# A change to a kernel

A Trainium2 kernel in raw Bass. Each change is traced through the code before it is run; then its result is given, and at the end why.

## The inputs

From the reference program:

~~~python
kernel_name = 'mk_vit_tower_d1_tok_img768_r4_33c351'
~~~

The reference program's inputs, by name, type and shape:

~~~text
x: float32 [16, 3, 96, 96]
L0_tok_g1: float32 [768]
L0_tok_Wp: float32 [768, 192]
L0_tok_bp: float32 [192]
L0_tok_g2: float32 [192]
L0_attn_w_qkv: float32 [192, 576]
L0_attn_w_out: float32 [192, 192]
L0_ffn_moe0_W1: float32 [192, 768]
L0_ffn_moe0_b1: float32 [768]
L0_ffn_moe0_W2: float32 [768, 192]
L0_ffn_moe0_b2: float32 [192]
L0_ffn_A1_W: float32 [5, 192, 768]
L0_ffn_A1_b: float32 [5, 768]
L0_ffn_A2_W: float32 [5, 768, 192]
L0_ffn_A2_b: float32 [5, 192]
L0_ffn_G_W: float32 [6, 192, 2]
L0_ffn_mids: int32 [64]
~~~

## The kernel

This version passes the check below. Parts that the changes do not touch are left out, as marked.

~~~python
from contextlib import ExitStack
import concourse.bass as bass
from concourse import mybir
F32, F32R = mybir.dt.float32, mybir.dt.float32r
ALU = mybir.AluOpType
ACT = mybir.ActivationFunctionType
AX = mybir.AxisListType
B, C, IMG, PATCH = 16, 3, 96, 16
G = IMG // PATCH
N = G * G
NCLS = 6
T = NCLS * B
NTOK = B * N
P = 128
TN = (0, 6, 14, 22, 30, N)
NT = len(TN) - 1
ROWS = tuple((TN[t + 1] - TN[t]) * B for t in range(NT))
PD = C * PATCH * PATCH
KT = PD // 128
E = 192
EH = E // 2
HEADS, D = 12, 16
SLOTS = 3
HALF = SLOTS * D
HPAD = 64
QR = HPAD + HALF
SP = SLOTS * N
SC = 2 * N
PR = HPAD + N
F = 768
M = F // 128
NE = 5
NU_E = 3
PPAD = 64
RING = 3
W1_STEPS = 6
UNIT = 2
NU = B // UNIT
CHUNK = 8
EPS_RMS, EPS_LN = 1e-4, 1e-5
GROUPS1 = ((0, 2), (2, 4), (4, 5))
GROUPS2 = ((0, 1), (1, 3), (3, 5))
XT_BANK, R1_BANK, EMB_BANK = (0, 1), 2, (3, 4, 5, 6, 7)
LN1_BANK, QK_BANK = (0, 1), (2, 3, 4, 5, 6, 7)
S_BANK, PV_BANK, KP_BANK, PT_BANK = (0, 1), (2, 3), (4, 5), (6, 7)
WO_BANK, LN2_BANK, GATE_BANK = (0, 1, 4, 5, 3), (6, 7), 4
HU_BANK, HV_BANK = (2, 3), (0, 1)
F1_BANK, YU_BANK, YV_BANK, YP_BANK, F2_BANK = (5, 4), 6, 7, 0, (2, 3)
WARM_BANK, WARM_UP, WARM_NORM = 2, 19, 5
def vit_tower(nc: bass.Bass, x, g1, wp, bp, g2, w_qkv, w_out, moe_w1, moe_b1, moe_w2, moe_b2,
              a1_w, a1_b, a2_w, a2_b, g_w, out):
    with ExitStack() as ctx:
        def sb(name, shape, dtype=F32):
            return ctx.enter_context(nc.sbuf_tensor(name, shape, dtype))
        def sem(name):
            return ctx.enter_context(nc.semaphore(name))
        bank = [ctx.enter_context(nc.psum_tensor(f"bank{i}", [128, 512], F32)) for i in range(8)]
# ... lines 58 to 75 left out
        slot_mask = sb("slot_mask", [QR, SLOTS])
        x_buf = sb("x_buf", [128, C * PATCH * IMG])
        x_sb = x_buf[0:B * G, :].rearrange("p (c f) -> p c f", c=C)
        xr_buf = sb("xr_buf", [128, C * G * PATCH * PATCH])
        x_r = xr_buf[0:B * G, :].rearrange("p (c w f) -> p c w f", c=C, w=G)
        xT_buf = sb("xT_buf", [128, KT * NTOK])
        xT = xT_buf[:].rearrange("p (k n) -> p k n", k=KT)
        squares = sb("squares", [T, PATCH, PATCH])
        h1 = xr_buf[:, 2 * B * SP:2 * B * SP + NT * E].rearrange("p (t e) -> p t e", t=NT)
        ss3 = sb("ss3", [T, C, G])
        ss = sb("ss", [T, G])
# ... lines 87 to 114 left out
        h1b = y
        xn2 = z
        x2T = sb("x2T", [EH + 1, 2, T])
        x2_hi, x2_lo = (sb(name, [EH + 1, 2, NTOK - T], F32R) for name in ("x2_hi", "x2_lo"))
# ... lines 119 to 124 left out
        yu_sb = y_sq
        x2P = sb("x2P", [EH + 1, 2, 2, PPAD])
        hc = sb("hc", [T, 2, E])
        lg6 = sb("lg6", [T, 2, NCLS])
        lg = sb("lg", [T, 2])
        gs = sb("gs", [T, 8])
        ge = sb("ge", [T, 2])
        gp = sb("gp", [T, 2])
        gk = sb("gk", [T, 2])
        gm = sb("gm", [T, 2])
        gn = sb("gn", [T, 2])
        cls_part = sb("cls_part", [T, E])
        res = xn
        x_in = [sem(f"x_in{c}") for c in range(C)]
        wp_in, vec_in, wqk_in, wo_in, w1_in, a1_in, gw_in, w2_in, a2_in = (
            sem(n) for n in ("wp_in", "vec_in", "wqk_in", "wo_in", "w1_in", "a1_in", "gw_in", "w2_in", "a2_in"))
        out_done = sem("out_done")
        consts, wpg_ready, r1_ready, z_ready, r2_ready, rs_ready, h0_ready, p_ready, h1b_ready, w1_high, \
            w1_split, pool_step = (
            sem(n) for n in ("consts", "wpg_ready", "r1_ready", "z_ready", "r2_ready", "rs_ready", "h0_ready", "p_ready", "h1b_ready", "w1_high", "w1_split",
                             "pool_step"))
        xt_ps, r1_ps, emb_ps, ln1_ps, qk_ps, s_ps, kp_ps, pt_ps, pv_ps, wo_ps, ln2_ps, gate_ps, hu_ps, hv_ps, \
            huT_ps, hvT_ps, f1_ps, yu_ps, yv_ps, yp_ps, f2_ps = (
                sem(n) for n in ("xt_ps", "r1_ps", "emb_ps", "ln1_ps", "qk_ps", "s_ps", "kp_ps", "pt_ps", "pv_ps",
                                 "wo_ps", "ln2_ps", "gate_ps", "hu_ps", "hv_ps", "huT_ps", "hvT_ps", "f1_ps",
                                 "yu_ps", "yv_ps", "yp_ps", "f2_ps"))
        masks, xr_ready, xt_ready, diag_ready, ms1_ready, y_ready, eps_ready, stat_ready, mv_ready, ve_ready, xn_ready, q_ready, kd_ready, max_ready, \
            sub_ready, sum_ready, inv_ready, ov_ready, h1_ready, xn2_ready, x2l_ready, gate_step, hc_ready, eT_ready, \
            yu_ready, part_ready, res_ready = (
                sem(n) for n in ("masks", "xr_ready", "xt_ready", "diag_ready", "ms1_ready", "y_ready", "eps_ready", "stat_ready",
                                 "mv_ready", "ve_ready", "xn_ready", "q_ready", "kd_ready", "max_ready", "sub_ready", "sum_ready",
                                 "inv_ready", "ov_ready", "h1_ready", "xn2_ready", "x2l_ready", "gate_step", "hc_ready",
                                 "eT_ready", "yu_ready", "part_ready", "res_ready"))
        ss_ready, ms2_ready, xnT_ready, k_ready, e_ready, pT_ready, kp_ready, oa_ready, x2T_ready, x2P_ready, x2h_ready, \
            ge_ready, hu_ready, hv_ready, h_ready = (
                sem(n) for n in ("ss_ready", "ms2_ready", "xnT_ready", "k_ready", "e_ready", "pT_ready", "kp_ready",
                                 "oa_ready", "x2T_ready", "x2P_ready", "x2h_ready", "ge_ready", "hu_ready", "hv_ready", "h_ready"))
        block = ctx.enter_context(nc.Block())
        @block.sync
        def _(sp):
            x_rows = x.rearrange("b c (h p) w -> c b h (p w)", p=PATCH)
            w_rows = wp.rearrange("(q p c) e -> p q (c e)", q=2, c=C)
            sp.dma_start(x_sb[:, 0, :], x_rows[0]).then_inc(x_in[0], 16)
            sp.dma_start(wp_g[:].rearrange("p (q c) e -> p q (c e)", q=2), w_rows).then_inc(wp_in, 16)
            sp.dma_start(g1_sb[:].rearrange("p (q c) -> p q c", q=2),
                         g1.rearrange("(q p c) -> p q c", q=2, c=C)).then_inc(wp_in, 16)
            for c in range(1, C):
                sp.dma_start(x_sb[:, c, :], x_rows[c]).then_inc(x_in[c], 16)
            for vec, dst in ((bp, bp_bc), (g2, g2_bc), (moe_b2, b2_bc)):
                sp.dma_start(dst[:], vec.rearrange("(o e) -> o e", o=1).broadcast_to([P, E])).then_inc(vec_in, 16)
            for k in range(2):
                sp.dma_start(wqk[:, k, :, 0:HALF], w_qkv[k * EH:(k + 1) * EH, 0:2 * E]
                             .rearrange("r (g f) -> r g f", f=HALF)).then_inc(wqk_in, 16)
            sp.wait_ge(xr_ready, C)
            sp.wait_ge(ss_ready, C * G + 1)
            sp.dma_start(w1[0:EH, :, :], moe_w1.rearrange("(k r) f -> r k f", k=2)).then_inc(w1_in, 16)
            sp.dma_start(w1[EH:EH + 1, 0, :], moe_b1.rearrange("(o f) -> o f", o=1)).then_inc(w1_in, 16)
            wo_rows = w_out.rearrange("(p g s d) e -> s p g d e", p=2, g=2, s=SLOTS)
            for s in range(SLOTS):
                for p in range(2):
                    sp.dma_start(wo[2 * D * s:2 * D * (s + 1), p, :], wo_rows[s, p]).then_inc(wo_in, 16)
            for k in range(2):
                sp.dma_start(gw[:, k, :, :], g_w[:, k * EH:(k + 1) * EH, :].rearrange("i r g -> r i g")) \
                    .then_inc(gw_in, 16)
            a1_rows = a1_w.rearrange("a (k r) f -> a r k f", k=2)
            for a in range(NE):
                sp.dma_start(a1[0:EH, a, :, :], a1_rows[a]).then_inc(a1_in, 16)
            sp.dma_start(a1[EH:EH + 1, :, 0, :], a1_b.rearrange("(o a) f -> o a f", o=1)).then_inc(a1_in, 16)
            for u in range(NU_E):
                rows = slice(2 * B * u, 2 * B * (u + 1))
                sp.dma_start(b2u[rows, :], a2_b[u:u + 1, :].broadcast_to([2 * B, E])).then_inc(a2_in, 16)
                for v in range(2):
                    rows = slice(B * (2 * u + v), B * (2 * u + v + 1))
                    sp.dma_start(b2v[rows, :], a2_b[3 + v:4 + v, :].broadcast_to([B, E])).then_inc(a2_in, 16)
            a2_rows = a2_w.rearrange("a (m r) e -> a r m e", m=M)
            for a in range(NE):
                sp.dma_start(a2[:, a, :, :], a2_rows[a]).then_inc(a2_in, 16)
            sp.dma_start(w2[:], moe_w2.rearrange("(m r) e -> r m e", m=M)).then_inc(w2_in, 16)
            out_rows = out.rearrange("b n e -> n b e")
            for t in range(NT):
                sp.wait_ge(res_ready, t + 1)
                sp.dma_start(out_rows[TN[t]:TN[t + 1]], res[0:ROWS[t], t, :]).then_inc(out_done, 16)
            sp.wait_ge(out_done, 16 * NT)
        @block.gpsimd
        def _(pool):
# ... lines 210 to 213 left out
            pool.wait_ge(wp_in, 32)
            for kt in range(KT):
                k = (kt % 2) * C + kt // 2
                nc.gpsimd.tensor_tensor(wp_g[:, k, :], wp_g[:, k, :], g1_sb[:, k:k + 1].broadcast_to([128, E]),
                                        ALU.mult).then_inc(wpg_ready, 1)
# ... lines 219 to 226 left out
            def scaled(t):
                pool.wait_ge(y_ready, t + 1)
                nc.gpsimd.tensor_tensor(z[0:ROWS[t], t, :], y[0:ROWS[t], t, :], g2_bc[0:ROWS[t], :],
                                        ALU.mult).then_inc(z_ready, 1)
            def inverse_std(w, group, n):
                pool.wait_ge(ve_ready, n)
                cols = slice(*group)
                nc.gpsimd.tensor_tensor(rs[:, w, cols], ve[:, w, cols], neg_half[:, 0:group[1] - group[0]],
                                        ALU.pow).then_inc(rs_ready, 1)
            pool.wait_ge(vec_in, 48)
# ... lines 237 to 254 left out
            def split_w1(i):
                for k in range(2):
                    rows, cols = slice(0, EH + 1 - k), slice(i * F // W1_STEPS, (i + 1) * F // W1_STEPS)
                    nc.gpsimd.tensor_tensor(w1_lo[rows, k, cols], w1[rows, k, cols], w1_hi[rows, k, cols],
                                            ALU.subtract).then_inc(w1_split, 1)
            pool.wait_ge(w1_high, 2)
            for u in range(NU):
# ... lines 262 to 267 left out
                if u < W1_STEPS:
                    split_w1(u)
            for i, group in enumerate(GROUPS2):
                inverse_std(1, group, len(GROUPS1) + i + 1)
            pool.wait_ge(h1_ready, NT)
            for t in range(1, NT):
                nc.gpsimd.tensor_tensor(h1b[0:ROWS[t], t, :], h1[0:ROWS[t], t, :], b2_bc[0:ROWS[t], :],
                                        ALU.add).then_inc(h1b_ready, 1)
        @block.tensor
        def _(pe):
            pe.wait_ge(consts, 1)
            def keep_warm(n):
                for _ in range(n):
                    nc.tensor.transpose(bank[WARM_BANK][:, 0:128], ident[:], ident[:])
            keep_warm(WARM_UP)
            def transpose_patches(kt):
                c, q = kt // 2, kt % 2
                if q == 0:
                    pe.wait_ge(xr_ready, c + 1)
                for half in range(2):
                    f = 2 * kt + half
                    if f >= 2:
                        pe.wait_ge(xt_ready, f - 1)
                    for w in range(3):
                        last = nc.tensor.transpose(bank[XT_BANK[f % 2]][:, w * T:(w + 1) * T], x_r[:, c, 3 * half + w, q * 128:(q + 1) * 128],
                                                   ident[0:T, 0:T])
                    last.then_inc(xt_ps, 1)
            def embed(kt, t):
                return nc.tensor.matmul(bank[EMB_BANK[t]][0:ROWS[t], 0:E], xT[:, kt, TN[t] * B:TN[t + 1] * B],
                                        wp_g[:, (kt % 2) * C + kt // 2, :], start=(kt == 0), stop=(kt == KT - 1))
            def embed_all(kt):
                pe.wait_ge(xt_ready, 2 * kt + 2)
                pe.wait_ge(wpg_ready, kt + 1)
                for t in range(NT):
                    embed(kt, t)
            transpose_patches(0)
            transpose_patches(1)
            for kt in range(KT - 3):
                embed_all(kt)
                transpose_patches(kt + 2)
            pe.wait_ge(diag_ready, 2)
            pe.wait_ge(consts, 3)
# ... lines 310 to 323 left out
                embed(KT - 2, t)
                embed(KT - 1, t).then_inc(emb_ps, 1)
            pe.wait_ge(ms1_ready, 1)
            keep_warm(WARM_NORM)
            for t in range(NT):
                pe.wait_ge(xn_ready, t + 1)
                if t >= 2:
                    pe.wait_ge(xnT_ready, t - 1)
                for k in range(2):
                    last = nc.tensor.transpose(bank[LN1_BANK[t % 2]][0:EH, k * ROWS[t]:(k + 1) * ROWS[t]],
                                               xn[0:ROWS[t], t, k * EH:(k + 1) * EH], ident[0:ROWS[t], 0:ROWS[t]])
                last.then_inc(ln1_ps, 1)
                if t % 2:
                    keep_warm(WARM_NORM)
            def project(ch):
                for s in range(4):
                    o = 4 * ch + s
                    if o >= len(QK_BANK):
                        pe.wait_ge(q_ready, o - len(QK_BANK) + 1)
                    for k in range(2):
                        last = nc.tensor.matmul(
                            bank[QK_BANK[o % len(QK_BANK)]][0:QR, 0:CHUNK * N],
                            wqk[:, k, 2 * s:2 * s + 2, :].rearrange("r g f -> r (g f)")[:, 0:QR],
                            xnT[:, k, ch * CHUNK:(ch + 1) * CHUNK, :].rearrange("r b n -> r (b n)"),
                            start=(k == 0), stop=(k == 1))
                    last.then_inc(qk_ps, 1)
            pe.wait_ge(xnT_ready, NT)
            pe.wait_ge(wqk_in, 32)
            pe.wait_ge(consts, 6)
            def scores(u):
                ch = u * UNIT // CHUNK
                pe.wait_ge(q_ready, 2 * (ch + 1))
                pe.wait_ge(k_ready, 3 * (ch + 1))
                pe.wait_ge(kd_ready, ch + 1)
                if u >= 2:
                    pe.wait_ge(sub_ready, u - 1)
                for i in range(UNIT):
                    for p in range(2):
                        n = 2 * i + p
                        last = nc.tensor.matmul(bank[S_BANK[u % 2]][0:SP, n * SC:(n + 1) * SC],
                                                q_bd[:, p, u * UNIT + i, :, :].rearrange("r s n -> r (s n)"),
                                                k_bd[:, p, u * UNIT + i, :, 0:N], start=True, stop=True)
                last.then_inc(s_ps, 1)
            def keys(u):
                pe.wait_ge(k_ready, 3 * (u * UNIT // CHUNK + 1))
                pe.wait_ge(kd_ready, u * UNIT // CHUNK + 1)
                if u >= 2:
                    pe.wait_ge(kp_ready, 2 * (u - 1))
                for i in range(UNIT):
                    for p in range(2):
                        n = 2 * i + p
                        last = nc.tensor.transpose(
                            bank[KP_BANK[u % 2]][0:PR, n * QR:(n + 1) * QR],
                            k_bd[:, p, u * UNIT + i, :, :].rearrange("r g j -> r (g j)")[:, 0:PR], ident[0:QR, 0:QR])
                last.then_inc(kp_ps, 1)
            def probs(u):
                pe.wait_ge(p_ready, u + 1)
                if u == 0:
                    pe.wait_ge(q_ready, 4)
                if u >= 2:
                    pe.wait_ge(pT_ready, u - 1)
                for n in range(2 * UNIT):
                    last = nc.tensor.transpose(
                        bank[PT_BANK[u % 2]][0:PR, n * SP:(n + 1) * SP],
                        p_sb[:, u % RING, 2 * n:2 * n + 2, :].rearrange("r g j -> r (g j)")[:, 0:PR], ident[0:SP, 0:SP])
                last.then_inc(pt_ps, 1)
            def values(u):
                pe.wait_ge(pT_ready, u + 1)
                pe.wait_ge(kp_ready, 2 * (u + 1))
                if u == 0:
                    pe.wait_ge(k_ready, 6)
                    pe.wait_ge(kd_ready, 2)
                if u >= 2:
                    pe.wait_ge(ov_ready, u - 1)
                    pe.wait_ge(oa_ready, 2 * (u - 1))
                for n in range(2 * UNIT):
                    last = nc.tensor.matmul(bank[PV_BANK[u % 2]][0:EH, n * SP:(n + 1) * SP],
                                            kp[:, u % 2, n].rearrange("r s g d -> r (s g d)"),
                                            pT[:, u % 2, n, :], start=True, stop=True)
                last.then_inc(pv_ps, 1)
            project(0)
            scores(0)
            scores(1)
            keys(0)
            project(1)
            scores(2)
            probs(0)
            for u in range(NU):
                if u + 1 < NU:
                    probs(u + 1)
                if u + RING < NU:
                    scores(u + RING)
                if u + 1 < NU:
                    keys(u + 1)
                values(u)
            pe.wait_ge(ov_ready, NU)
            pe.wait_ge(oa_ready, 2 * NU)
            pe.wait_ge(wo_in, 96)
            for t in range(NT):
                for p in range(2):
                    last = nc.tensor.matmul(bank[WO_BANK[t]][0:ROWS[t], 0:E],
                                            oT[:, p, TN[t]:TN[t + 1], :].rearrange("r n b -> r (n b)"),
                                            wo[:, p, :], start=(p == 0), stop=(p == 1))
                last.then_inc(wo_ps, 1)
            def transpose_ln2(t):
                pe.wait_ge(xn2_ready, t + 1)
                if t == 2:
                    pe.wait_ge(x2P_ready, 2)
                if t >= 3:
                    pe.wait_ge(x2l_ready, t - 2)
                for k in range(2):
                    last = nc.tensor.transpose(bank[LN2_BANK[t % 2]][0:EH, k * ROWS[t]:(k + 1) * ROWS[t]],
                                               xn2[0:ROWS[t], t, k * EH:(k + 1) * EH], ident[0:ROWS[t], 0:ROWS[t]])
                last.then_inc(ln2_ps, 1)
            HALVES = (slice(0, 512), slice(512, F))
            def hidden_u(j):
                cols = HALVES[j]
                for k in range(2):
                    rows = EH + 1 - k
                    for u in range(NU_E):
                        tok = slice(2 * B * u, 2 * B * (u + 1))
                        last = nc.tensor.matmul(bank[HU_BANK[j]][tok, 0:cols.stop - cols.start], x2T[0:rows, k, tok],
                                                a1[0:rows, u, k, cols], start=(k == 0), stop=(k == 1))
                last.then_inc(hu_ps, 1)
            def hidden_v(j):
                cols = HALVES[j]
                for k in range(2):
                    rows = EH + 1 - k
                    for v in range(2):
                        last = nc.tensor.matmul(
                            bank[HV_BANK[j]][PPAD * v:PPAD * (v + 1), 0:cols.stop - cols.start],
                            x2P[0:rows, k, v, :], a1[0:rows, 3 + v, k, cols], start=(k == 0), stop=(k == 1))
                last.then_inc(hv_ps, 1)
            def transpose_hidden(src, rows, banks, done):
                for j in range(2):
                    for i in range(3):
                        m = 3 * j + i
                        last = nc.tensor.transpose(bank[banks[j]][:, i * rows:(i + 1) * rows],
                                                   src[0:rows, m * 128:(m + 1) * 128], ident[0:rows, 0:rows])
                    last.then_inc(done, 1)
            def patch_hidden(m):
                if m >= 2:
                    pe.wait_ge(h_ready, m - 1)
                cols = slice(m * 128, (m + 1) * 128)
                n = 0
                for k in range(2):
                    rows = EH + 1 - k
                    for w, x2 in ((w1_hi, x2_hi), (w1_hi, x2_lo), (w1_lo, x2_hi)):
                        last = nc.tensor.matmul(bank[F1_BANK[m % 2]][:, 0:NTOK - T], w[0:rows, k, cols],
                                                x2[0:rows, k, :], start=(n == 0), stop=(n == 5))
                        n += 1
                last.then_inc(f1_ps, 1)
            transpose_ln2(0)
            pe.wait_ge(x2T_ready, 1)
            pe.wait_ge(gw_in, 32)
            pe.wait_ge(masks, 11)
            pe.wait_ge(h1_ready, 3)
            for k in range(2):
                last = nc.tensor.matmul(bank[GATE_BANK][0:T, 0:2 * NCLS], x2T[0:EH, k, 0:T],
                                        gw[:, k, :, :].rearrange("r i g -> r (i g)"), start=(k == 0), stop=(k == 1))
            last.then_inc(gate_ps, 1)
            pe.wait_ge(a1_in, 16 * (NE + 1))
            hidden_u(0)
            transpose_ln2(1)
            transpose_ln2(2)
            pe.wait_ge(h1_ready, NT)
            hidden_u(1)
            hidden_v(0)
            transpose_ln2(3)
            transpose_ln2(4)
            hidden_v(1)
            pe.wait_ge(x2h_ready, NT - 1)
            pe.wait_ge(x2l_ready, NT - 1)
            pe.wait_ge(w1_split, 2 * W1_STEPS)
            patch_hidden(0)
            pe.wait_ge(gate_step, 1)
            patch_hidden(1)
            pe.wait_ge(hu_ready, 2)
            transpose_hidden(hu, T, HU_BANK, huT_ps)
            patch_hidden(2)
            pe.wait_ge(hv_ready, 2)
            transpose_hidden(hv, 2 * PPAD, HV_BANK, hvT_ps)
            for m in range(3, M):
                patch_hidden(m)
            pe.wait_ge(eT_ready, 8)
# ... lines 509 to 514 left out
            for m in range(M):
                for u in range(NU_E):
                    tok = slice(2 * B * u, 2 * B * (u + 1))
                    last = nc.tensor.matmul(bank[YV_BANK][tok, 0:E], hvT[:, m, tok], a2[:, u, m, :],
                                            start=(m == 0), stop=(m == M - 1))
# ... lines 520 to 524 left out
            for t in range(1, NT):
                if t >= 3:
                    pe.wait_ge(res_ready, t - 1)
                for m in range(M):
                    last = nc.tensor.matmul(bank[F2_BANK[t % 2]][0:ROWS[t], 0:E],
                                            hT[:, m, TN[t] * B - T:TN[t + 1] * B - T], w2[:, m, :],
                                            start=(m == 0), stop=(m == M - 1))
                last.then_inc(f2_ps, 1)
        @block.scalar
        def _(act):
            act.wait_ge(consts, 1)
            nc.scalar.activation(squares[:, 0, :], ident[0:T, 0:PATCH], ACT.Square).then_inc(ss_ready, 1)
            patches = x_sb.rearrange("p c (r w f) -> p c w r f", r=PATCH, w=G)
            for c in range(C):
                act.wait_ge(x_in[c], 16)
                for w in range(G):
                    act.wait_ge(ss_ready, c * G + w + 1)
                    nc.scalar.activation(squares[:], patches[:, c, w], ACT.Square,
                                         accum_out=ss3[:, c, w:w + 1]).then_inc(ss_ready, 1)
            act.wait_ge(masks, 11)
            for t in range(NT):
                act.wait_ge(y_ready, t + 1)
                if t >= 1:
                    act.wait_ge(ms2_ready, t)
                nc.scalar.activation(y_sq[0:ROWS[t], :], y[0:ROWS[t], t, :], ACT.Square,
                                     accum_out=ms2[0:ROWS[t], t:t + 1]).then_inc(ms2_ready, 1)
            for t in range(NT):
                act.wait_ge(ln1_ps, t + 1)
                nc.scalar.activation(xnT[:, :, :, TN[t]:TN[t + 1]].rearrange("r k b n -> r k n b"),
                                     bank[LN1_BANK[t % 2]][0:EH, 0:2 * ROWS[t]]
                                     .rearrange("r (k n b) -> r k n b", k=2, b=B), ACT.Copy).then_inc(xnT_ready, 1)
            def take_k(ch):
                for p, hg in ((0, 0), (0, 1), (1, 0)):
                    act.wait_ge(qk_ps, 4 * ch + 2 + p + 1)
                    nc.scalar.activation(*key_block(k_bd, bank, ch, p, hg), ACT.Copy).then_inc(k_ready, 1)
            def exponentials(u):
                act.wait_ge(sub_ready, u + 1)
                if u >= RING:
                    act.wait_ge(p_ready, u - RING + 1)
                    act.wait_ge(sum_ready, u - RING + 1)
                nc.scalar.activation(e_sb[:, u % RING, :, :], s_sub[:, u % RING, :, :], ACT.Exp,
                                     scale=float(E) ** -0.5).then_inc(e_ready, 1)
            def copy_keys(u):
                act.wait_ge(kp_ps, u + 1)
                if u >= 2:
                    act.wait_ge(pv_ps, u - 1)
                src = bank[KP_BANK[u % 2]][0:PR, 0:4 * QR].rearrange("r (n c) -> r n c", n=4)
                for hg in range(2):
                    nc.scalar.activation(kp[:, u % 2, :, :, hg, :], src[:, :, hg * HPAD:hg * HPAD + HALF]
                                         .rearrange("r n (s d) -> r n s d", s=SLOTS), ACT.Copy).then_inc(kp_ready, 1)
            def copy_probs(u):
                act.wait_ge(pt_ps, u + 1)
                if u >= 2:
                    act.wait_ge(pv_ps, u - 1)
                nc.scalar.activation(pT[:, u % 2, :, :], bank[PT_BANK[u % 2]][0:PR, 0:4 * SP]
                                     .rearrange("r (n c) -> r n c", n=4), ACT.Copy).then_inc(pT_ready, 1)
            def take_values(u):
                act.wait_ge(pv_ps, u + 1)
                for s in (0, 1):
                    nc.scalar.activation(*value_block(oT, bank, u, s), ACT.Copy).then_inc(oa_ready, 1)
            act.wait_ge(consts, 6)
            take_k(0)
            exponentials(0)
# ... lines 588 to 592 left out
            for u in range(NU):
# ... lines 594 to 599 left out
                take_values(u)
            act.wait_ge(ln2_ps, 1)
            nc.scalar.activation(x2T[0:EH, :, :], bank[LN2_BANK[0]][0:EH, 0:2 * T].rearrange("r (k c) -> r k c", k=2),
                                 ACT.Copy).then_inc(x2T_ready, 1)
            for k in range(2):
                nc.scalar.activation(x2P[0:EH, k, :, 0:PPAD - B].rearrange("r v (u b) -> r v u b", u=NU_E),
                                     bank[LN2_BANK[0]][0:EH, k * T:(k + 1) * T]
                                     .rearrange("r (u v b) -> r v u b", u=NU_E, v=2), ACT.Copy).then_inc(x2P_ready, 1)
            act.wait_ge(masks, 11)
            for t in range(1, NT):
                act.wait_ge(ln2_ps, t + 1)
                nc.scalar.activation(x2_hi[0:EH, :, TN[t] * B - T:TN[t + 1] * B - T],
                                     bank[LN2_BANK[t % 2]][0:EH, 0:2 * ROWS[t]].rearrange("r (k c) -> r k c", k=2),
                                     ACT.Copy).then_inc(x2h_ready, 1)
            act.wait_ge(gate_step, 4)
            nc.scalar.activation(ge[:], gs[:, 1:3], ACT.Exp).then_inc(ge_ready, 1)
            for dst, rows, banks, done, ready in ((hu, T, HU_BANK, hu_ps, hu_ready),
                                                  (hv, 2 * PPAD, HV_BANK, hv_ps, hv_ready)):
                for j, (a, b) in enumerate(((0, 512), (512, F))):
                    act.wait_ge(done, j + 1)
                    nc.scalar.activation(dst[0:rows, a:b], bank[banks[j]][0:rows, 0:b - a], ACT.Gelu) \
                        .then_inc(ready, 1)
            for m in range(M):
                act.wait_ge(f1_ps, m + 1)
                nc.scalar.activation(hT[:, m, :], bank[F1_BANK[m % 2]][:, 0:NTOK - T], ACT.Gelu).then_inc(h_ready, 1)
        @block.vector
        def _(dve):
            dve.wait_ge(consts, 1)
            nc.vector.tensor_reduce(cls_mask[:], ident[0:T, 0:T].rearrange("p (i b) -> p i b", i=NCLS), AX.X,
                                    ALU.add).then_inc(masks, 1)
            nc.vector.tensor_reduce(
                slot_mask[:], ident[0:QR, :].rearrange("p (g f) -> p g f", g=2)[:, :, 0:HALF]
                .rearrange("p g (s d) -> p s g d", s=SLOTS), AX.XY, ALU.add).then_inc(masks, 1)
            nc.vector.memset(x2T[EH:EH + 1, 0, :], 1.0).then_inc(masks, 1)
            nc.vector.tensor_copy(x2_hi[EH:EH + 1, 0, :], ident[0:1,0:1].broadcast_to([1,NTOK-T])).then_inc(masks, 1)
            nc.vector.tensor_copy(x2_lo[EH:EH + 1, 0, :], ident[0:1,1:2].broadcast_to([1,NTOK-T])).then_inc(masks, 1)
            nc.vector.memset(x2P[EH:EH + 1, 0, :, :], 1.0).then_inc(masks, 1)
            nc.vector.memset(x2P[0:EH, :, :, PPAD - B:PPAD], 0.0).then_inc(masks, 1)
            nc.vector.memset(ms2[:], 0.0).then_inc(masks, 1)
            nc.vector.memset(mv[:], 0.0).then_inc(masks, 1)
            nc.vector.memset(ss_diag[:, N:N + 2, :], 0.0).then_inc(masks, 1)
            nc.vector.tensor_copy(unparity[:].rearrange("p (u v b) -> p v u b", u=NU_E, v=2),
                                  ident[:].rearrange("p (v c) -> p v c", v=2)[:, :, 0:PPAD - B]
                                  .rearrange("p v (u b) -> p v u b", u=NU_E)).then_inc(masks, 1)
            def regroup(c):
                dve.wait_ge(x_in[c], 16)
                nc.vector.tensor_copy(x_r[:, c, :, :].rearrange("p w (r f) -> p w r f", r=PATCH),
                                      x_sb[:, c, :].rearrange("p (r w f) -> p w r f", r=PATCH, w=G)) \
                    .then_inc(xr_ready, 1)
            def spread_sums():
                dve.wait_ge(ss_ready, C * G + 1)
                nc.vector.tensor_reduce(ss[:], ss3[:].rearrange("p c w -> p w c"), AX.X, ALU.add).then_inc(diag_ready, 1)
                dve.wait_ge(diag_ready, 1)
                nc.vector.tensor_tensor(ss_diag[:, 0:N, :].rearrange("p (h w) b -> p h w b", h=G),
                                        ss[:].rearrange("p (h w b) -> p h w b", h=1, b=1).broadcast_to([T, G, G, B]),
                                        ident[0:T, 0:T].rearrange("p (b h w) -> p h w b", b=B, w=1)
                                        .broadcast_to([T, G, G, B]), ALU.mult).then_inc(diag_ready, 1)
            def mean_squares():
                dve.wait_ge(r1_ps, 1)
                nc.vector.tensor_scalar(ms1[:], bank[R1_BANK][:, 0:NT], 1.0 / PD, EPS_RMS, ALU.mult,
                                        ALU.add).then_inc(ms1_ready, 1)
            regroup(0)
            for f in range(2 * KT):
                if f in (4, 6):
                    regroup(f // 2 - 1)
                if f == 8:
                    spread_sums()
                if f == 10:
                    mean_squares()
                kt, half = f // 2, f % 2
                dve.wait_ge(xt_ps, f + 1)
                nc.vector.tensor_copy(
                    xT[:, kt, :].rearrange("r (h w b) -> r w b h", h=G, w=G)[:, 3 * half:3 * half + 3],
                    bank[XT_BANK[f % 2]][:, 0:3 * T].rearrange("r (w b h) -> r w b h", w=3, b=B)).then_inc(xt_ready, 1)
            dve.wait_ge(vec_in, 48)
            dve.wait_ge(masks, 11)
            def embedded(t):
                dve.wait_ge(emb_ps, t + 1)
                if t == 0:
                    dve.wait_ge(r1_ready, 1)
                nc.vector.scalar_tensor_tensor(out=y[0:ROWS[t], t, :], in0=bank[EMB_BANK[t]][0:ROWS[t], 0:E],
                                               scalar=r1[0:ROWS[t], t:t + 1], in1=bp_bc[0:ROWS[t], :], op0=ALU.mult,
                                               op1=ALU.add).then_inc(y_ready, 1)
            def statistics(w, h, t, ready):
                dve.wait_ge(ready, t + 1)
                nc.vector.bn_stats(stats[0:ROWS[t], w, t, :], h[0:ROWS[t], t, :]).then_inc(stat_ready, 1)
            def moments(w, t):
                dve.wait_ge(stat_ready, NT * w + t + 1)
                nc.vector.bn_aggr(mv[0:ROWS[t], w, t, :], stats[0:ROWS[t], w, t, :]).then_inc(mv_ready, 1)
            def variance1(g):
                cols = slice(*GROUPS1[g])
                dve.wait_ge(eps_ready, g + 1)
                dve.wait_ge(mv_ready, GROUPS1[g][1])
                nc.vector.tensor_tensor(ve[:, 0, cols], eps_ms[:, cols], mv[:, 0, cols, 1], ALU.add).then_inc(ve_ready, 1)
            def eps1(g):
                cols = slice(*GROUPS1[g])
                dve.wait_ge(ms2_ready, GROUPS1[g][1])
                nc.vector.tensor_scalar(eps_ms[:, cols], ms2[:, cols], EPS_LN / E, EPS_LN * EPS_RMS, ALU.mult,
                                        ALU.add).then_inc(eps_ready, 1)
            def variance2(g):
                cols = slice(*GROUPS2[g])
                dve.wait_ge(mv_ready, NT + GROUPS2[g][1])
                nc.vector.tensor_scalar(ve[:, 1, cols], mv[:, 1, cols, 1], EPS_LN, None, ALU.add).then_inc(ve_ready, 1)
            def normalise(w, h, dst, g, ready):
                dve.wait_ge(rs_ready, len(GROUPS1) * w + g + 1)
                for t in range(*(GROUPS1, GROUPS2)[w][g]):
                    nc.vector.tensor_scalar(dst[0:ROWS[t], t, :], h[0:ROWS[t], t, :], mv[0:ROWS[t], w, t, 0:1],
                                            rs[0:ROWS[t], w, t:t + 1], ALU.subtract, ALU.mult).then_inc(ready, 1)
            embedded(0)
            embedded(1)
            statistics(0, z, 0, z_ready)
            statistics(0, z, 1, z_ready)
            eps1(0)
            moments(0, 0)
            moments(0, 1)
            embedded(2)
            variance1(0)
            embedded(3)
            statistics(0, z, 2, z_ready)
            embedded(4)
            normalise(0, z, xn, 0, xn_ready)
            statistics(0, z, 3, z_ready)
            eps1(1)
            moments(0, 2)
            moments(0, 3)
            variance1(1)
            statistics(0, z, 4, z_ready)
            eps1(2)
            moments(0, 4)
            variance1(2)
            normalise(0, z, xn, 1, xn_ready)
            normalise(0, z, xn, 2, xn_ready)
            dve.wait_ge(w1_in, 32)
            for k in range(2):
                nc.vector.tensor_copy(w1_hi[0:EH + 1 - k, k, :], w1[0:EH + 1 - k, k, :]).then_inc(w1_high, 1)
            def take_q(o, p, ch):
                dve.wait_ge(qk_ps, o + 1)
                nc.vector.tensor_tensor(
                    q_bd[:, p, ch * CHUNK:(ch + 1) * CHUNK, :, :],
                    bank[QK_BANK[o % len(QK_BANK)]][0:QR, 0:CHUNK * N].rearrange("r (b o n) -> r b o n", b=CHUNK, o=1)
                    .broadcast_to([QR, CHUNK, SLOTS, N]),
                    slot_mask[:].rearrange("r (o s q) -> r o s q", o=1, q=1)
                    .broadcast_to([QR, CHUNK, SLOTS, N]), ALU.mult).then_inc(q_ready, 1)
            def row_max(u):
                dve.wait_ge(s_ps, u + 1)
                s = bank[S_BANK[u % 2]][0:SP, 0:8 * N].rearrange("p (k j) -> p k j", k=8)
                if u >= RING:
                    dve.wait_ge(sub_ready, u - RING + 1)
                nc.vector.tensor_reduce(s_max[:, u % RING, :], s, AX.X, ALU.max).then_inc(max_ready, 1)
            def subtract_max(u):
                dve.wait_ge(max_ready, u + 1)
                if u >= RING:
                    dve.wait_ge(e_ready, u - RING + 1)
                s = bank[S_BANK[u % 2]][0:SP, 0:8 * N].rearrange("p (k j) -> p k j", k=8)
                nc.vector.tensor_tensor(s_sub[:, u % RING, :, :], s, s_max[:, u % RING, :]
                                        .rearrange("p (k o) -> p k o", o=1).broadcast_to([SP, 8, N]),
                                        ALU.subtract).then_inc(sub_ready, 1)
            def row_sum(u):
                dve.wait_ge(e_ready, u + 1)
                if u >= RING:
                    dve.wait_ge(inv_ready, u - RING + 1)
                nc.vector.tensor_reduce(e_sum[:, u % RING, :], e_sb[:, u % RING, :, :], AX.X, ALU.add).then_inc(sum_ready, 1)
            def invert_sum(u):
                dve.wait_ge(sum_ready, u + 1)
                if u >= RING:
                    dve.wait_ge(p_ready, u - RING + 1)
                nc.vector.reciprocal(e_inv[:, u % RING, :], e_sum[:, u % RING, :]).then_inc(inv_ready, 1)
            def take_values(u):
                dve.wait_ge(pv_ps, u + 1)
                nc.vector.tensor_copy(*value_block(oT, bank, u, 2)).then_inc(ov_ready, 1)
            def shift(u):
                row_max(u)
                subtract_max(u)
            def sums(u):
                row_sum(u)
                invert_sum(u)
            def take_k(ch):
                dve.wait_ge(qk_ps, 4 * ch + 4)
                if ch == 0:
                    dve.wait_ge(consts, 6)
                nc.vector.tensor_copy(*key_block(k_bd, bank, ch, 1, 1)).then_inc(kd_ready, 1)
            take_q(0, 0, 0)
            take_q(1, 1, 0)
# ... lines 783 to 797 left out
            def split_tokens(t):
                cols = slice(TN[t] * B - T, TN[t + 1] * B - T)
                src = bank[LN2_BANK[t % 2]][0:EH, 0:2 * ROWS[t]].rearrange("r (k c) -> r k c", k=2)
                dve.wait_ge(ln2_ps, t + 1)
                dve.wait_ge(x2h_ready, t)
                nc.vector.tensor_tensor(x2_lo[0:EH, :, cols], src, x2_hi[0:EH, :, cols],
                                        ALU.subtract).then_inc(x2l_ready, 1)
            dve.wait_ge(h0_ready, NT)
            def residual(t):
                dve.wait_ge(wo_ps, t + 1)
                nc.vector.tensor_tensor(h1[0:ROWS[t], t, :], bank[WO_BANK[t]][0:ROWS[t], 0:E], h0[0:ROWS[t], t, :],
                                        ALU.add).then_inc(h1_ready, 1)
            residual(0)
            statistics(1, h1, 0, h1_ready)
            moments(1, 0)
            variance2(0)
            residual(1)
            statistics(1, h1, 1, h1_ready)
            residual(2)
            normalise(1, h1, xn2, 0, xn2_ready)
            statistics(1, h1, 2, h1_ready)
            moments(1, 1)
            moments(1, 2)
            variance2(1)
            residual(3)
            statistics(1, h1, 3, h1_ready)
            residual(4)
            normalise(1, h1, xn2, 1, xn2_ready)
            statistics(1, h1, 4, h1_ready)
            moments(1, 3)
            moments(1, 4)
            variance2(2)
            split_tokens(1)
            split_tokens(2)
            normalise(1, h1, xn2, 2, xn2_ready)
            dve.wait_ge(gate_ps, 1)
            nc.vector.tensor_tensor(lg6[:], bank[GATE_BANK][0:T, 0:2 * NCLS].rearrange("p (i g) -> p g i", g=2),
                                    cls_mask[:].rearrange("p (o i) -> p o i", o=1).broadcast_to([T, 2, NCLS]),
                                    ALU.mult).then_inc(gate_step, 1)
            dve.wait_ge(gate_step, 1)
            nc.vector.tensor_reduce(lg[:], lg6[:], AX.X, ALU.add).then_inc(gate_step, 1)
            dve.wait_ge(gate_step, 2)
            nc.vector.tensor_reduce(gs[:, 0:1], lg[:], AX.X, ALU.max).then_inc(gate_step, 1)
            dve.wait_ge(gate_step, 3)
            nc.vector.tensor_scalar(gs[:, 1:3], lg[:], gs[:, 0:1], None, ALU.subtract).then_inc(gate_step, 1)
            split_tokens(3)
            split_tokens(4)
            dve.wait_ge(ge_ready, 1)
            nc.vector.tensor_reduce(gs[:, 3:4], ge[:], AX.X, ALU.add).then_inc(gate_step, 1)
# ... lines 847 to 865 left out
            dve.wait_ge(a2_in, 16 * (3 * NU_E + NE))
            nc.vector.scalar_tensor_tensor(out=hc[:, 0, :], in0=b2v[:], scalar=gn[:, 0:1], in1=h1[0:T, 0, :],
                                           op0=ALU.mult, op1=ALU.add).then_inc(hc_ready, 1)
            dve.wait_ge(hc_ready, 1)
# ... lines 870 to 896 left out
            for t in range(1, NT):
                dve.wait_ge(h1b_ready, t)
                dve.wait_ge(f2_ps, t)
                nc.vector.tensor_tensor(res[0:ROWS[t], t, :], bank[F2_BANK[t % 2]][0:ROWS[t], 0:E], h1b[0:ROWS[t], t, :],
                                        ALU.add).then_inc(res_ready, 1)
def key_block(k_bd, bank, ch, p, hg):
    rows = slice(hg * HPAD, hg * HPAD + HALF)
    return (k_bd[rows, p, ch * CHUNK:(ch + 1) * CHUNK, hg, 0:N],
            bank[QK_BANK[(4 * ch + 2 + p) % len(QK_BANK)]][rows, 0:CHUNK * N].rearrange("r (b n) -> r b n", b=CHUNK))
def value_block(oT, bank, u, s):
    rows = slice(2 * D * s, 2 * D * (s + 1))
    dst = oT[rows, :, :, u * UNIT:(u + 1) * UNIT].rearrange("r p n i -> r i p n")
    src = bank[PV_BANK[u % 2]][rows, 0:4 * SP].rearrange("r (i p s n) -> r i p s n", i=UNIT, p=2, s=SLOTS)[:, :, :, s, :]
    return dst, src
_INS = ['x', 'L0_tok_g1', 'L0_tok_Wp', 'L0_tok_bp', 'L0_tok_g2', 'L0_attn_w_qkv', 'L0_attn_w_out', 'L0_ffn_moe0_W1',
        'L0_ffn_moe0_b1', 'L0_ffn_moe0_W2', 'L0_ffn_moe0_b2', 'L0_ffn_A1_W', 'L0_ffn_A1_b', 'L0_ffn_A2_W',
        'L0_ffn_A2_b', 'L0_ffn_G_W']
def kernel(**inputs):
# ... lines 915 to 920 left out
    for name in _INS:
        a = _np.ascontiguousarray(inputs[name])
        arrays[f"in_{name}_dram"] = a
        args.append(nc.dram_tensor(f"in_{name}_dram", a.shape, _mybir.dt.from_np(a.dtype), kind="ExternalInput").ap())
    args.append(nc.dram_tensor("out_0_dram", (B, N, E), F32, kind="ExternalOutput").ap())
# ... lines 926 to 929 left out
~~~

## The check

Each version is built for the chip and then run in the instruction-level simulator with its race detector on. The run must end, and the outputs must be finite and agree with the reference within bounds. A version can fail by a data race, a semaphore race, a deadlock, NaN or inf, wrong values, a read of memory that it has not written, or a refusal by the build. The simulator fills memory that was never written with NaN and refuses most reads of bytes that still belong to an earlier tile.

## Change 1, to the kernel above

~~~diff
--- before.py
+++ after.py
@@ -38,6 +38,7 @@
 NU = B // UNIT
 CHUNK = 8
 EPS_RMS, EPS_LN = 1e-4, 1e-5
+HALVES = ((512, F), (0, 512))
 GROUPS1 = ((0, 2), (2, 4), (4, 5))
 GROUPS2 = ((0, 1), (1, 3), (3, 5))
 XT_BANK, R1_BANK, EMB_BANK = (0, 1), 2, (3, 4, 5, 6, 7)
@@ -164,7 +165,8 @@
         def _(sp):
             x_rows = x.rearrange("b c (h p) w -> c b h (p w)", p=PATCH)
             w_rows = wp.rearrange("(q p c) e -> p q (c e)", q=2, c=C)
-            sp.dma_start(x_sb[:, 0, :], x_rows[0]).then_inc(x_in[0], 16)
+            for rows in (slice(0, PATCH * IMG // 2), slice(PATCH * IMG // 2, PATCH * IMG)):
+                sp.dma_start(x_sb[:, 0, rows], x_rows[0][:, :, rows]).then_inc(x_in[0], 16)
             sp.dma_start(wp_g[:].rearrange("p (q c) e -> p q (c e)", q=2), w_rows).then_inc(wp_in, 16)
             sp.dma_start(g1_sb[:].rearrange("p (q c) -> p q c", q=2),
                          g1.rearrange("(q p c) -> p q c", q=2, c=C)).then_inc(wp_in, 16)
@@ -175,7 +177,7 @@
             for k in range(2):
                 sp.dma_start(wqk[:, k, :, 0:HALF], w_qkv[k * EH:(k + 1) * EH, 0:2 * E]
                              .rearrange("r (g f) -> r g f", f=HALF)).then_inc(wqk_in, 16)
-            sp.wait_ge(xr_ready, C)
+            sp.wait_ge(xr_ready, C + 1)
             sp.wait_ge(ss_ready, C * G + 1)
             sp.dma_start(w1[0:EH, :, :], moe_w1.rearrange("(k r) f -> r k f", k=2)).then_inc(w1_in, 16)
             sp.dma_start(w1[EH:EH + 1, 0, :], moe_b1.rearrange("(o f) -> o f", o=1)).then_inc(w1_in, 16)
@@ -282,8 +284,8 @@
             keep_warm(WARM_UP)
             def transpose_patches(kt):
                 c, q = kt // 2, kt % 2
-                if q == 0:
-                    pe.wait_ge(xr_ready, c + 1)
+                if c == 0 or q == 0:
+                    pe.wait_ge(xr_ready, kt + 1 if c == 0 else c + 2)
                 for half in range(2):
                     f = 2 * kt + half
                     if f >= 2:
@@ -335,8 +337,8 @@
                 last.then_inc(ln1_ps, 1)
                 if t % 2:
                     keep_warm(WARM_NORM)
-            def project(ch):
-                for s in range(4):
+            def project(ch, outs):
+                for s in outs:
                     o = 4 * ch + s
                     if o >= len(QK_BANK):
                         pe.wait_ge(q_ready, o - len(QK_BANK) + 1)
@@ -401,11 +403,12 @@
                                             kp[:, u % 2, n].rearrange("r s g d -> r (s g d)"),
                                             pT[:, u % 2, n, :], start=True, stop=True)
                 last.then_inc(pv_ps, 1)
-            project(0)
+            project(0, range(4))
+            project(1, range(1))
             scores(0)
             scores(1)
             keys(0)
-            project(1)
+            project(1, range(1, 4))
             scores(2)
             probs(0)
             for u in range(NU):
@@ -435,9 +438,8 @@
                     last = nc.tensor.transpose(bank[LN2_BANK[t % 2]][0:EH, k * ROWS[t]:(k + 1) * ROWS[t]],
                                                xn2[0:ROWS[t], t, k * EH:(k + 1) * EH], ident[0:ROWS[t], 0:ROWS[t]])
                 last.then_inc(ln2_ps, 1)
-            HALVES = (slice(0, 512), slice(512, F))
             def hidden_u(j):
-                cols = HALVES[j]
+                cols = slice(*HALVES[j])
                 for k in range(2):
                     rows = EH + 1 - k
                     for u in range(NU_E):
@@ -446,7 +448,7 @@
                                                 a1[0:rows, u, k, cols], start=(k == 0), stop=(k == 1))
                 last.then_inc(hu_ps, 1)
             def hidden_v(j):
-                cols = HALVES[j]
+                cols = slice(*HALVES[j])
                 for k in range(2):
                     rows = EH + 1 - k
                     for v in range(2):
@@ -488,9 +490,9 @@
             transpose_ln2(2)
             pe.wait_ge(h1_ready, NT)
             hidden_u(1)
-            hidden_v(0)
             transpose_ln2(3)
             transpose_ln2(4)
+            hidden_v(0)
             hidden_v(1)
             pe.wait_ge(x2h_ready, NT - 1)
             pe.wait_ge(x2l_ready, NT - 1)
@@ -536,7 +538,7 @@
             nc.scalar.activation(squares[:, 0, :], ident[0:T, 0:PATCH], ACT.Square).then_inc(ss_ready, 1)
             patches = x_sb.rearrange("p c (r w f) -> p c w r f", r=PATCH, w=G)
             for c in range(C):
-                act.wait_ge(x_in[c], 16)
+                act.wait_ge(x_in[c], 16 if c else 32)
                 for w in range(G):
                     act.wait_ge(ss_ready, c * G + w + 1)
                     nc.scalar.activation(squares[:], patches[:, c, w], ACT.Square,
@@ -615,7 +617,7 @@
             nc.scalar.activation(ge[:], gs[:, 1:3], ACT.Exp).then_inc(ge_ready, 1)
             for dst, rows, banks, done, ready in ((hu, T, HU_BANK, hu_ps, hu_ready),
                                                   (hv, 2 * PPAD, HV_BANK, hv_ps, hv_ready)):
-                for j, (a, b) in enumerate(((0, 512), (512, F))):
+                for j, (a, b) in enumerate(HALVES):
                     act.wait_ge(done, j + 1)
                     nc.scalar.activation(dst[0:rows, a:b], bank[banks[j]][0:rows, 0:b - a], ACT.Gelu) \
                         .then_inc(ready, 1)
@@ -641,6 +643,12 @@
             nc.vector.tensor_copy(unparity[:].rearrange("p (u v b) -> p v u b", u=NU_E, v=2),
                                   ident[:].rearrange("p (v c) -> p v c", v=2)[:, :, 0:PPAD - B]
                                   .rearrange("p v (u b) -> p v u b", u=NU_E)).then_inc(masks, 1)
+            def regroup_half(q):
+                dve.wait_ge(x_in[0], 16 * (q + 1))
+                nc.vector.tensor_copy(
+                    x_r[:, 0, :, q * 128:(q + 1) * 128].rearrange("p w (r f) -> p w r f", f=PATCH),
+                    x_sb[:, 0, q * PATCH * IMG // 2:(q + 1) * PATCH * IMG // 2]
+                    .rearrange("p (r w f) -> p w r f", w=G, f=PATCH)).then_inc(xr_ready, 1)
             def regroup(c):
                 dve.wait_ge(x_in[c], 16)
                 nc.vector.tensor_copy(x_r[:, c, :, :].rearrange("p w (r f) -> p w r f", r=PATCH),
@@ -658,8 +666,10 @@
                 dve.wait_ge(r1_ps, 1)
                 nc.vector.tensor_scalar(ms1[:], bank[R1_BANK][:, 0:NT], 1.0 / PD, EPS_RMS, ALU.mult,
                                         ALU.add).then_inc(ms1_ready, 1)
-            regroup(0)
+            regroup_half(0)
             for f in range(2 * KT):
+                if f == 2:
+                    regroup_half(1)
                 if f in (4, 6):
                     regroup(f // 2 - 1)
                 if f == 8:
@@ -708,11 +718,11 @@
             embedded(0)
             embedded(1)
             statistics(0, z, 0, z_ready)
+            embedded(2)
             statistics(0, z, 1, z_ready)
             eps1(0)
             moments(0, 0)
             moments(0, 1)
-            embedded(2)
             variance1(0)
             embedded(3)
             statistics(0, z, 2, z_ready)
@@ -828,8 +838,8 @@
             moments(1, 4)
             variance2(2)
             split_tokens(1)
+            normalise(1, h1, xn2, 2, xn2_ready)
             split_tokens(2)
-            normalise(1, h1, xn2, 2, xn2_ready)
             dve.wait_ge(gate_ps, 1)
             nc.vector.tensor_tensor(lg6[:], bank[GATE_BANK][0:T, 0:2 * NCLS].rearrange("p (i g) -> p g i", g=2),
                                     cls_mask[:].rearrange("p (o i) -> p o i", o=1).broadcast_to([T, 2, NCLS]),
~~~

### Trace

1. The diff, hunk by hunk:
 - `HALVES` becomes a module tuple of pairs, with the 512..768 half first.
 - The channel 0 load becomes two DMAs, both `.then_inc(x_in[0], 16)`, into columns 0..768 and 768..1536 of `x_sb[:, 0]`.
 - SP waits `xr_ready` for `C + 1` instead of `C`.
 - `transpose_patches` waits `xr_ready` for `kt + 1` when c is 0, else `c + 2`.
 - `project` takes its outputs as an argument; output o=4 (bank 6) moves ahead of `scores(0)`.
 - `hidden_u` and `hidden_v` slice with `HALVES`; `hidden_v(0)` moves after `transpose_ln2(4)`.
 - ACT waits `x_in[0]` for 32, and its Gelu loop runs over `HALVES`.
 - DVE gains `regroup_half(q)`, called for 0 before the loop and for 1 at f=2.
 - `embedded(2)` moves up; `normalise(1, ..., 2, ...)` moves ahead of `split_tokens(2)`.

2. Shapes of the new load. The source `x_rows[0][:, :, rows]` is 16 by 6 by 768 and the destination is 96 rows by 768. The original DMA had the same 16-by-6 against 96 form with 1536 columns. PATCH*IMG is 1536, so the halves cover 0..768 and 768..1536 without overlap.

3. Shapes of `regroup_half`. For q=0 the destination is columns 0..128 of `x_r[:, 0]`, seen as w=6, r=8, f=16. The source is 768 values as r=8, w=6, f=16, reordered to w, r, f. For q=1 both start halfway. A patch has r*16+f from 0 to 255, so r 0..7 fills exactly 0..128. The copy is legal SBUF to SBUF work on VectorE, and its bytes are those of one load each.

4. The counts on `x_in[0]`. SP issues both DMAs back to back, with no wait between. Each adds 16, so the total is 32. ACT's wait is `16 if c else 32`, which asks for the whole total and therefore needs both loads. The DVE wait is `dve.wait_ge(x_in[0], 16 * (q + 1))`: 16 for q=0, and 32 for q=1.

5. Can the 16 be met by anything other than the first DMA? The Trainium skill's DMA page states that a DMA's increment of 16 is the sum of separate completions from up to 16 engines, and that with two DMAs in flight on one semaphore a wait for the first count can pass before the first DMA has landed, because the later DMA's early completions fill it. With 8 increments from the first and 8 from the second, `x_in[0]` stands at 16. HWDGE widens this: if k is below 16, the sequencer posts 16 - k at once.

6. Does the shared queue order them? Both come from SP. The same page says completion is not FIFO per issuing engine. A later DMA's increments on one engine say nothing about the earlier DMA's other engines. The only order would be a wait between the issues, and none is printed. So the wait for 16 can be met by different sets of increments, while `regroup_half(0)` reads columns 0..768 that may still be arriving. This is a fault in the semaphore protocol itself, before the stale read is considered.

7. Do other loads in the file rely on such a partial count? `wp_in` is waited at 32 for two DMAs, `vec_in` at 48 for three, `wqk_in` at 32 for two and `w1_in` at 32 for two. `wo_in` is waited at 96 for six, `a1_in` at 96 for six and `a2_in` at 224 for 9+5 DMAs. Each is a full total. The three `x_in` semaphores were separate per channel. The wait for 16 of 32 is new.

8. The `xr_ready` chain. Increments come from DVE in the order half 0, half 1, channel 1, channel 2: 1 to 4. PE waits: kt=0 for 1, kt=1 for 2, kt=2 for 3, kt=4 for 4; kt=3 and kt=5 follow. SP waits 4. Deadlock at the start? `transpose_patches(0)` emits f=0 and f=1 after 1; DVE copies both, then does half 1 at f=2, which releases `transpose_patches(1)`. No cycle.

9. `project(1, range(1))`: o=4 goes to `QK_BANK[4]`, bank 6, with no `q_ready` wait since 4 is below 6. The last earlier user of bank 6 is `embed` for t=3, read by `embedded(3)`. That lies upstream of `xn_ready` and `xnT_ready` NT, which PE waits for first. Later `probs(0)` takes bank 6 after `q_ready` 4. The `qk_ps` order stays o=0 to 7; o=6 waits `q_ready` 1. Lines 783 to 797 are left out, so DVE's later `take_q` calls are not seen.

10. `HALVES`: j=0 now puts 256 columns in bank 2 and j=1 puts 512 in bank 3, both within a bank. ACT reads `bank[banks[j]][0:rows, 0:b - a]` with the same pairs, so `hu` and `hv` land in their proper columns. `transpose_hidden` waits both halves ready.

11. `hidden_v(0)` later: bank 0 and `x2P` were already released by the `h1_ready` and `x2P_ready` waits. `transpose_ln2(3)` needs `xn2_ready` 4 and `x2l_ready` 1; `transpose_ln2(4)` needs `x2l_ready` 2. DVE reaches `split_tokens(2)` after `variance2(2)` and Pool's power, and its `ln2_ps` 3 comes from `transpose_ln2(2)`, earlier on PE. These waits form no cycle.

12. `embedded(2)` early: it waits `emb_ps` 3, which no later DVE work gates, and it releases Pool sooner. Pool lines 237 to 254 are left out, but the `y_ready` order is unchanged.

13. Weighing: the later moves close on their waits. The partial wait on `x_in[0]` does not: two unordered DMAs feed it and a count of 16 is ambiguous. It is met at the first regroup and is a property of the protocol on every schedule, so a detector should report a semaphore race. An unordered read of `x_sb` is the second way the same fault could be named. Forecast: C.

Verdict before the run: it fails with a semaphore race (chance of passing: 6 in 100).

### Result

The version failed with a semaphore race.

~~~text
SemaphoreRace: DVE (I-1013) waits for semaphore $100 x_in0 >= 16, which can be met by SP (I-52) (incremented it to 16) and also by SP (I-53) (incremented it to 32): on hardware the wait may pass after either.
~~~

## Trying a fix

Steps 4 to 6 already found this fault. The message names the DVE wait for `x_in0 >= 16` in `regroup_half(0)`; I-52 and I-53 are the two channel 0 loads from SP, reaching 16 and 32. Each half needs its own semaphore, and ACT, which reads both, must wait for both.

~~~diff
--- before.py
+++ after.py
@@ -137,5 +137,5 @@
         cls_part = sb("cls_part", [T, E])
         res = xn
-        x_in = [sem(f"x_in{c}") for c in range(C)]
+        x_in = [sem(f"x_in{c}") for c in range(C + 1)]
         wp_in, vec_in, wqk_in, wo_in, w1_in, a1_in, gw_in, w2_in, a2_in = (
             sem(n) for n in ("wp_in", "vec_in", "wqk_in", "wo_in", "w1_in", "a1_in", "gw_in", "w2_in", "a2_in"))
@@ -166,6 +166,7 @@
             x_rows = x.rearrange("b c (h p) w -> c b h (p w)", p=PATCH)
             w_rows = wp.rearrange("(q p c) e -> p q (c e)", q=2, c=C)
-            for rows in (slice(0, PATCH * IMG // 2), slice(PATCH * IMG // 2, PATCH * IMG)):
-                sp.dma_start(x_sb[:, 0, rows], x_rows[0][:, :, rows]).then_inc(x_in[0], 16)
+            for q in range(2):
+                rows = slice(q * PATCH * IMG // 2, (q + 1) * PATCH * IMG // 2)
+                sp.dma_start(x_sb[:, 0, rows], x_rows[0][:, :, rows]).then_inc(x_in[q * C], 16)
             sp.dma_start(wp_g[:].rearrange("p (q c) e -> p q (c e)", q=2), w_rows).then_inc(wp_in, 16)
             sp.dma_start(g1_sb[:].rearrange("p (q c) -> p q c", q=2),
@@ -539,5 +540,7 @@
             patches = x_sb.rearrange("p c (r w f) -> p c w r f", r=PATCH, w=G)
             for c in range(C):
-                act.wait_ge(x_in[c], 16 if c else 32)
+                act.wait_ge(x_in[c], 16)
+                if c == 0:
+                    act.wait_ge(x_in[C], 16)
                 for w in range(G):
                     act.wait_ge(ss_ready, c * G + w + 1)
@@ -645,5 +648,5 @@
                                   .rearrange("p v (u b) -> p v u b", u=NU_E)).then_inc(masks, 1)
             def regroup_half(q):
-                dve.wait_ge(x_in[0], 16 * (q + 1))
+                dve.wait_ge(x_in[q * C], 16)
                 nc.vector.tensor_copy(
                     x_r[:, 0, :, q * 128:(q + 1) * 128].rearrange("p w (r f) -> p w r f", f=PATCH),
~~~

With `x_in[0]` and `x_in[C]` fed by one DMA each, a count of 16 can only mean that the whole half has landed. The indices 1 and 2 stay with the other channels, and ACT waits for both halves. One more semaphore is used. The main risk is a fault hidden behind the first, likely a left-out wait that still expects the old `xr_ready` count. The printed waits close, so a pass is expected. Chance of passing: 87 in 100.

The patched version passed the check.

The pass confirms that one semaphore per half removes the reported race, and that no second fault shows in the check; the patched version was not run on a chip. The patch cures the fault and adds no order beyond it: DVE can still start on the first half before the second lands, and ACT needed both halves already. It costs one more semaphore and gives up no part of the change. The try says that each half needs its own semaphore, which is too strict: a wait on SP for `x_in[0]` to reach 16 between the two issues would also order the increments, but the two loads would then not be in flight together. The left-out wait that the forecast feared was a guess; no fault from one showed.

## Why change 1 failed

A wait for part of the total of a semaphore that several DMAs raise is safe only if each increment that it does not count is ordered after the wait or after the increments that it counts. SP issues both channel 0 loads with no wait between them, so the second load's increments are ordered after neither. The message reports this case, and the skill's DMA page warns of it for two DMAs in flight. Before the change, `x_in[0]` had one DMA and its readers waited for its full 16, so no increment was left to confuse them.

On a chip. A chip would be harmed too: by the DMA page, the copy could read columns 0..768 of `x_sb` before they landed (stale data; not run).

The trace in hindsight. The forecast of the trace was right. Steps 4 to 6 decided it and hold. Recounted: 1536 splits into 768 and 768; `a2_in` is 16 * (3 * 3 + 5) = 224; `xr_ready` reaches 4; bank 6 is `QK_BANK[4]`. Steps 9 and 12 leaned on left-out lines only to say that they are not seen. Step 13 allowed that the same fault might be named as an unordered read; the message names the semaphore. The later moves, closed in steps 8 to 12, fit the patched version, which keeps them and passes.

To carry over. When several DMAs share one semaphore, check every wait for less than the full total: unless the later DMAs are ordered after that wait, or after the completion of the DMAs that it counts, a partial count does not say which DMA landed.
